# A change to a kernel

A Trainium2 kernel in raw Bass. Each change is traced through the code before it is run; then its result is given, and at the end why.

## The inputs

From the reference program:

~~~python
kernel_name = 'mk_gnn_ffn_d2_gnn_r16_1f9b7b'
~~~

The reference program's inputs, by name, type and shape:

~~~text
x: float32 [625, 768]
src: int32 [10000]
dst: int32 [10000]
edge_type_34: int32 [10000]
L0_gnn_W1: float32 [768, 768]
L0_gnn_a_src1: float32 [8, 96]
L0_gnn_a_dst1: float32 [8, 96]
L0_gnn_b1: float32 [768]
L0_gnn_W2: float32 [768, 768]
L0_gnn_a_src2: float32 [1, 768]
L0_gnn_a_dst2: float32 [1, 768]
L0_gnn_b2: float32 [768]
L0_ffn_router_w: float32 [8, 768]
L0_ffn_w1: float32 [8, 768, 192]
L0_ffn_b1: float32 [8, 192]
L0_ffn_w2: float32 [8, 192, 768]
L0_ffn_b2: float32 [8, 768]
L1_gnn_W_rel: float32 [34, 768, 768]
L1_gnn_W_root: float32 [768, 768]
L1_gnn_b_rgcn: float32 [768]
L1_gnn_W_gcn: float32 [768, 768]
L1_gnn_b_gcn: float32 [768]
L1_ffn_router_w: float32 [8, 768]
L1_ffn_probe_w: float32 [24, 768]
L1_ffn_router_emb: float32 [8, 24]
L1_ffn_fatigue: float32 [8]
L1_ffn_energy: float32 [8]
L1_ffn_w_fast1: float32 [8, 768, 192]
L1_ffn_w_slow1: float32 [8, 768, 192]
L1_ffn_h_fast1: float32 [8, 768, 192]
L1_ffn_m_gate1: float32 [8]
L1_ffn_b1: float32 [8, 192]
L1_ffn_w_fast2: float32 [8, 192, 768]
L1_ffn_w_slow2: float32 [8, 192, 768]
L1_ffn_h_fast2: float32 [8, 192, 768]
L1_ffn_m_gate2: float32 [8]
L1_ffn_b2: float32 [8, 768]
~~~

## The kernel

This version passes the check below. Parts that the changes do not touch are left out, as marked.

~~~python
import concourse.bass as bass
from concourse import mybir
from contextlib import ExitStack, contextmanager
FP32, FP16, BF16, I32 = (mybir.dt.float32, mybir.dt.float16, mybir.dt.bfloat16, mybir.dt.int32)
ALU = mybir.AluOpType
ACT = mybir.ActivationFunctionType
AX = mybir.AxisListType
N, C = 625, 768
E_EDGES = 10000
P, NT = 125, 5
PP = P + 1
KC = C // 128
HC = C // 2
EP, EJ = 125, 80
REL = 34
W_SCALE = 64.0
T1 = REL + E_EDGES // 128
# ... lines 18 to 20 left out
HOTS = 8
PREFIX_AT = 24
NEG = -1.0e30
HALF = 313
XW = 2 * HALF
# ... lines 26 to 29 left out
AHEAD = 4
EXP, F, FT = 8, 192, 12
class Tally:
    def __init__(self, sem):
        self.sem, self.base, self.n = sem, 0, 0
    def value(self):
        return self.base + self.n
    def up(self, ins, k=1):
        ins.then_inc(self.sem, k)
        self.n += k
        return ins
    @contextmanager
    def loop(self, i, per, times, first=0):
        start = self.n - first * per
        self.base, self.n = i * per + start, 0
        yield
        assert self.n == per, (self.n, per)
        self.base, self.n = 0, start + per * times
def chain(eng, tally):
    def link(ins):
        tally.up(ins)
        eng.wait_ge(tally.sem, tally.value())
    return link
def bc(ap, shape):
    return ap.to_broadcast(shape)
class Core:
    def __init__(self, nc, ctx, ins, out):
        self.nc, self.ctx, self.ins, self.out = nc, ctx, ins, out
        self.sems = []
        self.dve_chain = Tally(self.sem("dve_chain"))
        self.act_chain = Tally(self.sem("act_chain"))
        self.pool_chain = Tally(self.sem("pool_chain"))
        self.sems = []
    def sem(self, name):
        handle = self.nc.alloc_semaphore(name)
        self.sems.append(handle)
        return handle
    def end_phase(self):
        self.nc.clear_and_free_semaphores(self.sems)
        self.nc.all_engine_barrier()
        self.sems = []
    def sb(self, name, shape, dt, ctx=None):
        return (ctx or self.ctx).enter_context(self.nc.sbuf_tensor(name, shape, dt))
    def pb(self, name, shape, dt=FP32, ctx=None):
        return (ctx or self.ctx).enter_context(self.nc.psum_tensor(name, shape, dt))
def edge_phase(K):
    nc, ins = K.nc, K.ins
    with ExitStack() as ctx:
        sb = lambda n, s, d: K.sb(n, s, d, ctx)
        edges_in = sb("edges_in", [EP, 3, EJ], I32)
        srcf, dstf, etf, key = (sb(n, [EP, EJ], FP32) for n in ("srcf", "dstf", "etf", "key"))
        record = K.table["record"]
        empty = sb("empty", [128, 4 * T1], FP32)
        zero = sb("zero", [128, 1], FP32)
        zero16 = sb("zero16", [EP, 512], FP16)
        iota_n = sb("iota_n", [EP, N], FP16)
        iota_t = sb("iota_t", [128, T1], FP32)
        iota_g = sb("iota_g", [128, REL], FP32)
        lane = K.table["lane"]
        tri = sb("tri", [EP, EP], FP32)
        ones = sb("ones", [EP, 128], FP32)
        GJ = REL * EJ
        R, notR, same, first = (sb(n, [EP, GJ], FP16) for n in ("R", "notR", "same", "first"))
        Rkey, lastkey, cmp_ = (sb(n, [EP, GJ], FP32) for n in ("Rkey", "lastkey", "cmp_"))
        S = sb("S", [EP, 2, GJ], FP32)
        rowcnt = sb("rowcnt", [EP, 2, REL], FP32)
# ... lines 96 to 101 stand in the diff
        oh_s = sb("oh_s", [EP, HOTS, N], FP16)
        oh_d = sb("oh_d", [EP, HOTS, N], FP16)
        c3 = sb("c3", [128, T1 * REL], FP32)
        relf = K.table["relf"]
# ... lines 106 to 116 stand in the diff
            acc = K.pb("acc", [128, 8, 512], FP32, pctx)
            REST = N - 512
            def count_piece(i, piece):
                if piece == 0:
# ... lines 121 to 126 stand in the diff
                for a, name in ((1, "dst"), (0, "src"), (2, "edge_type_34")):
                    eng.dma_start(edges_in[:, a, :], ins[name].rearrange("(p j) -> p j", j=EJ)).then_inc(s["edges_loaded"], 16)
                eng.dma_start(K.x[:, :, :], ins["x"].rearrange("(i p) c -> p i c", p=P)).then_inc(s["x_loaded"], 16)
                eng.wait_ge(s["consts_ready"], 10)
# ... lines 131 to 137 stand in the diff
                ready = s["consts_ready"]
                eng.sem_inc(s["hots_free"], HOTS)
                eng.iota(iota_n[:, :], pattern=[[1, N]], base=0, channel_multiplier=0, allow_small_or_imprecise_dtypes=True).then_inc(ready, 1)
                eng.memset(zero16[:, :], 0.0).then_inc(ready, 1)
                eng.memset(zero[:, :], 0.0).then_inc(ready, 1)
                eng.iota(iota_g[:, :], pattern=[[1, REL]], base=0, channel_multiplier=0, allow_small_or_imprecise_dtypes=True).then_inc(ready, 1)
                eng.iota(iota_t[:, :], pattern=[[1, T1]], base=0, channel_multiplier=0, allow_small_or_imprecise_dtypes=True).then_inc(ready, 1)
                eng.iota(lane[:, :], pattern=[[0, 1]], base=N, channel_multiplier=1, allow_small_or_imprecise_dtypes=True).then_inc(ready, 1)
                eng.memset(empty[:, :], 0.0).then_inc(ready, 1)
                eng.memset(ones[:, :], 1.0).then_inc(ready, 1)
                link = chain(eng, K.pool_chain)
                link(eng.memset(tri[:, :], 1.0))
                link(eng.memset(K.ident[:, :], 0.0))
                link(eng.memset(K.below[:, :], 1.0))
                eng.affine_select(out=tri[:, :], in_=tri[:, :], compare_op=ALU.is_gt, fill=0.0, base=0,
                                  pattern=[[1, EP]], channel_multiplier=-1).then_inc(ready, 1)
                eng.affine_select(out=K.ident[:, :], in_=K.ident[:, :], compare_op=ALU.not_equal, fill=1.0, base=0,
                                  pattern=[[1, 128]], channel_multiplier=-1).then_inc(ready, 1)
                eng.affine_select(out=K.below[:, :], in_=K.below[:, :], compare_op=ALU.is_gt, fill=0.0, base=0,
                                  pattern=[[-1, 128]], channel_multiplier=1).then_inc(ready, 1)
                eng.wait_ge(s["emptied"], 16)
                eng.wait_ge(s["ranks_ready"], 1)
                scatter_records(K, eng, s["tabled"], 0, TABLED_FIRST)
                eng.wait_ge(s["tabled"], 16 * TABLED_FIRST)
            @block.vector
            def _(eng):
                link = chain(eng, K.dve_chain)
                def hots(a, b):
                    for j in range(a, b):
                        u = j % HOTS
                        eng.wait_ge(s["hots_free"], j + 1)
                        eng.tensor_scalar(oh_s[:, u, :], iota_n[:, :], srcf[:, j:j + 1], None, ALU.is_equal)
                        eng.tensor_scalar(oh_d[:, u, :], iota_n[:, :], dstf[:, j:j + 1], None, ALU.is_equal).then_inc(s["hots_ready"], 1)
                g2 = lambda a: a[:, :].rearrange("p (g j) -> p g j", j=EJ)
                eb = lambda a: bc(a[:, :].unsqueeze(1), [EP, REL, EJ])
                ib = bc(iota_g[0:EP, :].unsqueeze(2), [EP, REL, EJ])
                zb = bc(zero[0:EP, :], [EP, GJ])
                eng.wait_ge(s["edges_loaded"], 48)
                eng.wait_ge(s["consts_ready"], 11)
                link(eng.tensor_copy(dstf[:, :], edges_in[:, 1, :]))
                link(eng.tensor_copy(srcf[:, :], edges_in[:, 0, :]))
                link(eng.tensor_copy(etf[:, :], edges_in[:, 2, :]))
                link(eng.tensor_tensor(g2(R), eb(etf), ib, ALU.is_equal))
                hots(0, HOTS)
                link(eng.tensor_copy(K.ident16[:, :], K.ident[:, :]))
                link(eng.tensor_scalar(record[:, :, 0], srcf[:, :], 1.0, None, ALU.add))
                link(eng.tensor_scalar(record[:, :, 1], dstf[:, :], 1.0, None, ALU.add))
                link(eng.scalar_tensor_tensor(key[:, :], etf[:, :], 1024.0, record[:, :, 1], ALU.mult, ALU.add))
                link(eng.tensor_scalar(notR[:, :], R[:, :], -1.0, 1.0, ALU.mult, ALU.add))
                link(eng.tensor_tensor(g2(Rkey), g2(R), eb(key), ALU.mult))
                hots(HOTS, HOTS + 3)
                link(eng.tensor_tensor_scan(lastkey[:, :], notR[:, :], Rkey[:, :], -1.0, ALU.mult, ALU.add))
                hots(HOTS + 3, HOTS + 7)
                link(eng.memset(same[:, 0:1], 0.0))
                link(eng.tensor_tensor(same[:, 1:GJ], lastkey[:, 0:GJ - 1], Rkey[:, 1:GJ], ALU.is_equal))
                link(eng.tensor_tensor(first[:, :], R[:, :], same[:, :], ALU.subtract))
                hots(HOTS + 7, HOTS + 10)
                link(eng.tensor_tensor_scan(S[:, 0, :], first[:, :], zb, 0.0, ALU.add, ALU.add))
                hots(HOTS + 10, HOTS + 13)
                link(eng.tensor_tensor_scan(S[:, 1, :], same[:, :], zb, 0.0, ALU.add, ALU.add))
                last = S[:, :, :].rearrange("p a (g j) -> p a g j", j=EJ)[:, :, :, EJ - 1]
# ... lines 199 to 207 stand in the diff
                link(eng.scalar_tensor_tensor(d["nt"][:, :], d["fits"][:, :], 1.0, total[:, 1, :], ALU.is_lt, ALU.mult))
                link(eng.tensor_tensor(d["nt"][:, :], d["nt"][:, :], total[:, 0, :], ALU.add))
                link(eng.tensor_scalar(d["nt"][:, :], d["nt"][:, :], 127.0, 128.0, ALU.add, ALU.max))
                link(eng.tensor_copy(nti[:, :], d["nt"][:, :]))
                link(eng.tensor_scalar(nti[:, :], nti[:, :], 7, None, ALU.logical_shift_right))
# ... lines 213 to 219 stand in the diff
                link(eng.tensor_tensor(before[:, 1, :], before[:, 1, :], d["c"][0:EP, :], ALU.mult))
                link(eng.scalar_tensor_tensor(k[0:EP, :], k[0:EP, :], 512.0, before[:, 1, :], ALU.mult, ALU.add))
                link(eng.scalar_tensor_tensor(k[0:EP, :], d["fits"][0:EP, :], 256.0, k[0:EP, :], ALU.mult, ALU.add))
                over_g = lambda a: bc(a[0:EP, :].unsqueeze(2), [EP, REL, EJ])
                ranks = [S[:, a, :].rearrange("p (g j) -> p g j", j=EJ) for a in range(2)]
                link(eng.tensor_tensor(g2(cmp_), ranks[1], over_g(d["c"]), ALU.mult))
                link(eng.scalar_tensor_tensor(g2(cmp_), ranks[0], 512.0, g2(cmp_), ALU.mult, ALU.add))
                link(eng.tensor_tensor(g2(cmp_), g2(cmp_), over_g(k), ALU.add))
                hots(PREFIX_AT + 4, PREFIX_AT + 8)
                link(eng.tensor_tensor(cmp_[:, :], cmp_[:, :], R[:, :], ALU.mult))
                link(eng.tensor_reduce(code[:, :], g2(cmp_).rearrange("p g j -> p j g"), AX.X, ALU.add))
                link(eng.tensor_copy(codei[:, :], code[:, :]))
                link(eng.tensor_scalar(parti[:, :], codei[:, :], 9, None, ALU.logical_shift_right))
                link(eng.tensor_copy(place[:, :], parti[:, :]))
                link(eng.tensor_scalar(parti[:, :], parti[:, :], 7, 7, ALU.logical_shift_right, ALU.logical_shift_left))
                link(eng.tensor_copy(beside[:, :], parti[:, :]))
                link(eng.tensor_scalar(parti[:, :], codei[:, :], 255, None, ALU.bitwise_and))
                link(eng.tensor_copy(code[:, :], parti[:, :]))
                link(eng.tensor_tensor(beside[:, :], beside[:, :], code[:, :], ALU.add))
                link(eng.tensor_scalar(beside[:, :], beside[:, :], float(128 * T1 - 1), None, ALU.add))
                link(eng.tensor_scalar(parti[:, :], codei[:, :], 256, 8, ALU.bitwise_and, ALU.logical_shift_right))
                link(eng.tensor_copy(code[:, :], parti[:, :]))
                link(eng.tensor_tensor(second[:, :], second[:, :], code[:, :], ALU.mult))
                link(eng.tensor_tensor(beside[:, :], beside[:, :], place[:, :], ALU.subtract))
                link(eng.tensor_tensor(beside[:, :], beside[:, :], second[:, :], ALU.mult))
                eng.tensor_tensor(rowi[:, :], place[:, :], beside[:, :], ALU.add).then_inc(s["ranks_ready"], 1)
                hots(PREFIX_AT + 8, EJ)
# ... lines 247 to 255 stand in the diff
                link(eng.tensor_scalar(relf[:, :], relf[:, :], float(REL - 1), None, ALU.min))
                link(eng.memset(firstf[:, 0:1], 1.0))
                link(eng.tensor_tensor(firstf[:, 1:T1], relf[:, 1:T1], relf[:, 0:T1 - 1], ALU.not_equal))
                link(eng.tensor_copy(K.rel_row[:, :], relf[0:1, :]))
                link(eng.scalar_tensor_tensor(firstf[:, :], relf[:, :], float(REL - 1), firstf[:, :], ALU.is_lt, ALU.mult))
                link(eng.tensor_scalar(livef[:, 0:TURNS], iota_t[0:1, 0:TURNS], float(UN), d["tin"][0:1, REL - 1:REL], ALU.mult, ALU.is_lt))
                link(eng.tensor_reduce(livef[:, TURNS:TURNS + 1], livef[:, 0:TURNS], AX.X, ALU.add))
                link(eng.tensor_copy(K.live_row[:, :], livef[:, :]))
                link(eng.tensor_copy(reli[:, :], relf[:, :]))
                link(eng.tensor_scalar(reli[:, :], reli[:, :], 1, None, ALU.bitwise_and))
                link(eng.tensor_copy(tmp[:, :], reli[:, :]))
                link(eng.tensor_scalar(tmp[:, :], tmp[:, :], -1.0, 2.0, ALU.mult, ALU.add))
                link(eng.tensor_tensor(firstf[:, :], firstf[:, :], tmp[:, :], ALU.mult))
                link(eng.tensor_copy(K.first_row[:, :], firstf[0:1, :]))
                for i in range(NT):
                    eng.wait_ge(s["ct_stored"], i + 1)
                    link(eng.tensor_scalar(K.maskT[:, i, :], CT[:, i, :], 0.0, NEG, ALU.is_equal, ALU.mult))
                link(eng.tensor_reduce(K.deg[:, :], CT[:, :, :], AX.X, ALU.add))
            @block.scalar
            def _(eng):
                eng.wait_ge(s["products_done"], 1)
                for i in range(NT):
                    for piece in range(2 if i < NT - 1 else 1):
                        a, cols = count_piece(i, piece)
                        eng.copy(K.counts[:, i, cols], a).then_inc(s["counts_stored"], 1)
                for i in range(NT):
                    eng.wait_ge(s["transposed"], i + 1)
                    eng.copy(CT[:, i, :], acc[0:P, 2 * (i % 2):2 + 2 * (i % 2), :].rearrange("p b n -> p (b n)")[:, 0:N]).then_inc(s["ct_stored"], 1)
            @block.tensor
            def _(eng):
                kw = dict(skip_group_check=True)
                eng.wait_ge(s["consts_ready"], 11)
                def zeros(banks, m, start, stop):
                    for b in banks:
                        last = eng.matmul(acc[0:m, b, :], zero16[:, 0:m], zero16[:, :], start=start, stop=stop, **kw)
                    return last
                def column(j, u):
                    eng.wait_ge(s["hots_ready"], j + 1)
                    if isinstance(j, int):
# ... lines 295 to 320 stand in the diff
                    if i >= 2:
                        eng.wait_ge(s["ct_stored"], i - 1)
                    for k in range(NT):
                        flat = acc[0:P, 2 * (i % 2):2 + 2 * (i % 2), :].rearrange("p b n -> p (b n)")
                        lo, hi = k * P, (k + 1) * P
                        src = K.counts[:, k, i * P:(i + 1) * P]
                        if hi <= 512:
                            last = eng.transpose(flat[:, lo:hi], src, K.ident[0:P, 0:P])
                        else:
                            c = 512 - lo
                            eng.matmul(flat[:, lo:512], src, K.ident[0:P, 0:c], start=True, stop=True)
                            last = eng.matmul(flat[:, 512:hi], src, K.ident[0:P, c:P], start=True, stop=True)
                    last.then_inc(s["transposed"], 1)
def scatter_records(K, eng, done, first, end):
    for j in range(first, end):
        eng.indirect_dma_start(out=K.slot_dram, out_offset=bass.IndirectOffsetOnAxis(ap=K.table["rowi"][:, j:j + 1], axis=0),
                               in_=K.table["record"][:, j, :], in_offset=None).then_inc(done, 16)
def turn_tables(K, eng, loaded, turned_ps):
    eng.wait_ge(loaded, 16)
    for a in range(2):
        for b in range(2):
            at = (a * 2 + b) * T1
            last = eng.transpose(turned_ps[:, at:at + T1], K.table["tables"][:, a, :, b], K.ident[0:T1, 0:T1])
    return last
def slot_columns(K, eng, link, turned, turned_ps):
    slots, none, tmp, relf, lane = (K.table[n] for n in ("slots", "none", "tmp", "relf", "lane"))
    link(eng.memset(K.slot_idx[:, T1:T1 + AHEAD, 0], 0))
    link(eng.memset(K.slot_idx[:, T1:T1 + AHEAD, 1], 2 * N))
    link(eng.memset(K.dst_col[:, T1:T1 + AHEAD, :], -1.0))
    link(eng.memset(K.dst16[:, T1:T1 + AHEAD], -1.0))
    link(eng.memset(K.row_base[:, T1:T1 + AHEAD], 0.0))
    link(eng.memset(K.row_move[:, T1:T1 + AHEAD], 0.0))
    eng.wait_ge(turned, 1)
    link(eng.tensor_copy(slots[:, :, :, :].rearrange("p a b t -> p (a b t)"), turned_ps))
    link(eng.tensor_scalar(none[:, :, :], slots[:, :, 0, :], 0.0, None, ALU.is_equal))
    link(eng.tensor_scalar(K.slot_idx[:, 0:T1, 0], slots[:, 0, 0, :], 1.0, 0.0, ALU.subtract, ALU.max))
    link(eng.scalar_tensor_tensor(tmp[:, :], none[:, 1, :], 2.0 * N, slots[:, 1, 0, :], ALU.mult, ALU.add))
    link(eng.tensor_scalar(K.slot_idx[:, 0:T1, 1], tmp[:, :], 1.0, None, ALU.subtract))
    link(eng.tensor_scalar(K.dst_col[:, 0:T1, 0], slots[:, 0, 1, :], 1.0, None, ALU.subtract))
    link(eng.scalar_tensor_tensor(tmp[:, :], none[:, 1, :], -1.0, slots[:, 1, 1, :], ALU.mult, ALU.add))
    link(eng.tensor_scalar(K.dst_col[:, 0:T1, 1], tmp[:, :], 1.0, None, ALU.subtract))
    link(eng.tensor_copy(K.dst16[:, 0:T1], K.dst_col[:, 0:T1, 0]))
    link(eng.tensor_scalar(tmp[:, :], none[:, 0, :], lane[:, :], None, ALU.mult))
# ... lines 364 to 371 stand in the diff
    def gather_inv(u):
        eng.indirect_dma_start(out=got[:, u:u + 1], out_offset=None, in_=K.qinv_dram,
                               in_offset=bass.IndirectOffsetOnAxis(ap=pair[:, u:u + 1], axis=0)).then_inc(s["gathered_%d" % u], 16)
    eng.tensor_copy(pair[:, :], K.slot_pair[:, start:start + IDX_BUFS]).then_inc(s["pair_ready"], 1)
    eng.wait_ge(s["pair_ready"], 1)
    for u in range(IDX_BUFS):
        gather_inv(u)
    times = (end - start) // IDX_BUFS
    with eng.Fori(1, times) as i:
        for u in range(IDX_BUFS):
            t = i * IDX_BUFS + (start + u)
            eng.wait_ge(s["gathered_%d" % u], i * 16)
            eng.tensor_copy(K.slot_inv[:, bass.ds(t, 1)], got[:, u:u + 1])
            eng.tensor_copy(pair[:, u:u + 1], K.slot_pair[:, bass.ds(t, 1)]).then_inc(s["pair_ready"], 1)
            eng.wait_ge(s["pair_ready"], i * IDX_BUFS + (u + 2 - IDX_BUFS))
            eng.nop(nofuse=True)
            gather_inv(u)
    for u in range(IDX_BUFS):
        eng.wait_ge(s["gathered_%d" % u], times * 16)
        eng.tensor_copy(K.slot_inv[:, end + u:end + u + 1], got[:, u:u + 1])
class Transposed:
    def __init__(self, K, name, src, xT, parts, psum, norm=None, halves=None):
        self.K, self.src, self.xT, self.parts, self.psum, self.norm, self.halves = K, src, xT, parts, psum, norm, halves
        self.s = {n: K.sem(name + "_" + n) for n in ("var_ready", "sd_ready", "rows_ready", "hi_ready", "lo_ready", "transposed", "copied_even", "copied_odd")}
        if norm:
            self.stats, self.mv, self.sd = norm["stats"], norm["mv"], norm["sd"]
    def _view(self, i):
        p = self.psum[i % 2][:, :, 0:KC * PP].rearrange("p a (k n) -> p a k n", n=PP)[:, :, :, 0:P]
        return self.xT[:, :, :, i * P:(i + 1) * P], p
    def _copy(self, eng, i):
        self_s = self.s
        out, src = self._view(i)
        eng.wait_ge(self_s["transposed"], i + 1)
        for a in range(2):
            if i % 2:
                last = eng.tensor_copy(out[:, a], src[:, a])
            else:
                last = eng.copy(out[:, a], src[:, a])
        last.then_inc(self_s[("copied_even", "copied_odd")[i % 2]], 1)
    def vector(self, eng):
        K, s = self.K, self.s
        link = chain(eng, K.dve_chain)
        if self.norm:
            for i in range(NT):
                for h in range(2):
                    eng.bn_stats(self.stats[:, i, h, :], K.x[:, i, h * HC:(h + 1) * HC])
            link(eng.memset(self.xT[:, :, :, N:XW], 0.0))
            for i in range(NT):
                last = eng.bn_aggr(self.mv[:, i, :], self.stats[:, i, :, :].rearrange("p a b -> p (a b)"))
            link(last)
            eng.tensor_scalar(self.sd[:, :], self.mv[:, :, 1], 1e-5, None, ALU.add).then_inc(s["var_ready"], 1)
            eng.wait_ge(s["sd_ready"], 1)
            link(eng.reciprocal(self.sd[:, :], self.sd[:, :]))
        else:
            link(eng.memset(self.xT[:, :, :, N:XW], 0.0))
        def add_halves(i):
            loads, other = self.halves
            eng.wait_ge(loads[i], 64)
            eng.tensor_tensor(self.src[:, i, :], self.src[:, i, :], other[:, i, :], ALU.add).then_inc(s["rows_ready"], 1)
        if self.halves:
            add_halves(0)
        for i in range(NT):
            if self.halves and i + 1 < NT:
                add_halves(i + 1)
            if self.norm:
                eng.tensor_scalar(self.src[:, i, :], K.x[:, i, :], self.mv[:, i, 0:1], self.sd[:, i:i + 1], ALU.subtract, ALU.mult
# ... lines 438 to 443 left out
        K, s = self.K, self.s
# ... lines 445 to 457 left out
        K, s = self.K, self.s
# ... lines 459 to 470 left out
class Weights:
    def __init__(self, K, name, dram, stage, parts, group=2):
        self.K, self.dram, self.stage, self.parts = K, dram, stage, parts
# ... lines 474 to 486 left out
    def scalar(self, eng):
        for k in range(self.chunks):
            self.loaded(eng, k)
            eng.activation(self.parts[:, 0, k, :], self.stage[:, k, :], ACT.Copy, scale=W_SCALE).then_inc(self.s_hi, 1)
    def vector(self, eng, first=0, end=None):
        for k in range(first, end or self.chunks):
            eng.wait_ge(self.s_hi, k + 1)
            eng.scalar_tensor_tensor(self.parts[:, 1, k, :], self.stage[:, k, :], W_SCALE, self.parts[:, 0, k, :],
# ... lines 495 to 497 left out
def three_products(eng, out_halves, xh, xl, wh, wl, first, last, **kw):
    ins = None
    for x, ws in ((xh, (wh, wl)), (xl, (wh,))):
        for w in ws:
            for h, out in enumerate(out_halves):
                n = out.shape[-1]
                ins = eng.matmul(out, x, w[:, h * n:(h + 1) * n], start=first and x is xh and w is wh,
                                 stop=last and x is xl, **kw)
    return ins
def project_tiles(eng, psum, xT, W, waits, done, free=None, free_base=0):
    for i in range(NT):
# ... lines 509 to 511 left out
        tok = slice(i * P, (i + 1) * P)
# ... lines 513 to 521 left out
def gat_project(K, name, B, src, norm, w, a_src, a_dst, heads, ch, h_sb):
    nc = K.nc
    with ExitStack() as ctx:
# ... lines 525 to 568 left out
        def _(eng):
            T.scalar(eng)
            W.scalar(eng)
            for i in range(NT):
                eng.wait_ge(s["projected"], i + 1)
                for b in range(2):
# ... lines 575 to 580 left out
                    last = eng.activation(out, ps, ACT.Copy, scale=1.0 / W_SCALE)
# ... lines 582 to 595 left out
def gat_attend(K, name, B, heads, ch, h_sb, finish):
    nc = K.nc
    pair = min(heads, 2)
    with ExitStack() as ctx:
        psum = K.pb(name + "_ps", [128, 8, 512], FP32, ctx)
        flat = lambda b: psum[:, b:b + 2, :].rearrange("p b n -> p (b n)")
        row = lambda b: flat(b)[0:P, 0:N]
# ... lines 603 to 606 left out
        junk = B["parts"][:, :, :, :].bitcast(BF16).rearrange("p i a c -> p (i a c)")[:, 0:NT * N].rearrange("p (i n) -> p i n", n=N)
# ... lines 608 to 615 left out
        def turns(eng, step, tally=None, per=0):
# ... lines 617 to 634 left out
        def _(eng):
# ... lines 636 to 668 left out
            def normalise(h, b):
# ... lines 670 to 672 left out
                link(eng.reciprocal(rec[:, :], rec[:, :]))
                cols = slice(h * ch, (h + 1) * ch) if isinstance(h, int) else bass.ds(h * ch, ch)
                eng.tensor_tensor(B["g"][:, :, cols], sums[b][:, :, 0:ch], bc(rec[:, :].unsqueeze(2), [P, NT, ch]), ALU.mult
# ... lines 676 to 780 left out
def gat_phase(K):
    nc, ins = K.nc, K.ins
    with ExitStack() as ctx:
        sb = lambda n, s, d: K.sb(n, s, d, ctx)
        B = {
# ... lines 786 to 790 left out
            "max_cur": sb("max_cur", [P, 2, NT], FP32), "rec": sb("rec", [P, NT], FP32), "rows": sb("spread", [P, 2, 2, N], FP32), "bias": sb("bias", [P, C], FP32), "g": sb("g", [P, NT, C], FP32),
            "t1": sb("t1", [P, 2, N], FP32), "arg": sb("arg", [P, 2, N], FP32), "ex": sb("ex", [P, 2, N], FP32),
# ... lines 793 to 796 left out
        B["prob"] = [a[:, 0:NT * N].rearrange("p (k n) -> p k n", n=N) for a in (
# ... lines 798 to 817 left out
        def residual(eng, link, s, psum):
# ... lines 819 to 821 left out
            for i in range(NT):
# ... lines 823 to 825 left out
                link(eng.reciprocal(rec[:, i:i + 1], rec[:, i:i + 1]))
# ... lines 827 to 831 left out
def ffn_phase(K, layer):
# ... lines 833 to 837 left out
    with ExitStack() as ctx:
        sb = lambda n, s, d: K.sb("f%d_%s" % (layer, n), s, d, ctx)
# ... lines 840 to 854 left out
        wTf = early[0:EXP, 4 * C:4 * C + 2 * N].bitcast(FP32)
# ... lines 856 to 933 left out
        def _(eng):
            link = chain(eng, K.dve_chain)
            def cut(c):
                eng.wait_ge(s["w_hi"], c + 1)
                eng.scalar_tensor_tensor(w_all[:, 1, c, :], stage[:, c % 4, :], W_SCALE, w_all[:, 0, c, :], ALU.mult, ALU.subtract
# ... lines 939 to 942 left out
            eng.scalar_tensor_tensor(rT[:, 1, :, :], rps, W_SCALE, rT[:, 0, :, :], ALU.mult, ALU.subtract).then_inc(s["rt_lo"], 1)
            eng.wait_ge(s["small_loaded"], small_loads)
            link(eng.tensor_scalar(b2p[:, 0, :], b2[:, :], W_SCALE, None, ALU.mult))
            link(eng.scalar_tensor_tensor(b2p[:, 1, :], b2[:, :], W_SCALE, b2p[:, 0, :], ALU.mult, ALU.subtract))
            if layer == 1:
# ... lines 948 to 951 left out
                link(eng.reciprocal(en[:, :, 3], en[:, :, 3]))
# ... lines 953 to 957 left out
            link(eng.tensor_scalar(lg[:, :, :], psum[0:P, 1, 0:NT * NR].rearrange("p (i r) -> p i r", r=NR), 1.0 / W_SCALE, None, ALU.mult))
            eng.wait_ge(s["pool_ready"], pool_ready)
            logit = lg[:, :, 0:EXP]
            if layer == 1:
# ... lines 962 to 967 left out
                link(eng.reciprocal(tok[:, :, 1], tok[:, :, 1]))
# ... lines 969 to 991 left out
            link(eng.reciprocal(wk[:, :, 0], wk[:, :, 0]))
# ... lines 993 to 999 left out
            link(eng.tensor_copy(wTf[:, :], psum[0:EXP, 2:4, :].rearrange("p b n -> p (b n)")[:, 0:N]))
            link(eng.memset(wT[:, :, N:XW], 0.0))
            link(eng.tensor_copy(wT[:, 0, 0:N], wTf[:, :]))
            link(eng.tensor_tensor(wT[:, 1, 0:N], wTf[:, :], wT[:, 0, 0:N], ALU.subtract))
# ... lines 1004 to 1007 left out
        def _(eng):
            def cut(c):
                eng.wait_ge(s_up[c % 4], 16 * (c // 4 + 1))
                eng.activation(w_all[:, 0, c, :], stage[:, c % 4, :], ACT.Copy, scale=W_SCALE).then_inc(s["w_hi"], 1)
# ... lines 1012 to 1014 left out
            eng.activation(rT[:, 0, :, :], rps, ACT.Copy, scale=W_SCALE).then_inc(s["rt_hi"], 1)
# ... lines 1016 to 1028 left out
        def _(eng):
# ... lines 1030 to 1037 left out
            for i in range(NT):
                tok_ = slice(i * P, (i + 1) * P)
# ... lines 1040 to 1050 left out
        with ExitStack() as main_ctx:
# ... lines 1052 to 1058 left out
            up = [psum[:, 2 * b:2 * b + 2, 0:HALF] for b in range(2)]
            wbc = [psum[:, 4 + 2 * b:6 + 2 * b, 0:HALF] for b in range(2)]
# ... lines 1061 to 1073 left out
            def _(eng):
                with eng.Fori(0, FT // per_turn) as j:
                    for v in range(per_turn):
                        u, f = v % 2, j * per_turn + v
                        if u == 1:
# ... lines 1079 to 1084 left out
                            eng.activation(w_down[:, 0, bass.ds(c, 1), :].rearrange("p a n -> p (a n)"), stage[:, (base + slot) * per, :], ACT.Copy,
                                           scale=W_SCALE).then_inc(s["cut_hi"], 1)
                        eng.wait_ge(s["up_ready"], f + 1)
                        eng.activation(halves(h[:, u, :]), up[u], ACT.Gelu if layer == 0 else ACT.Relu,
                                       bias=b1[:, bass.ds(f, 1)], scale=1.0 / W_SCALE).then_inc(s["h_ready"], 1)
# ... lines 1090 to 1092 left out
            def _(eng):
                link = chain(eng, K.dve_chain)
                def merge(c, slot):
                    eng.wait_ge(s_down[slot], (c - slot) * (8 * per) + 16 * per)
                    a, b, h_ = (stage[:, slot * per + n, :] for n in range(3))
                    for t in range(2):
                        cols = slice(t * C, (t + 1) * C)
                        last = eng.scalar_tensor_tensor(a[:, cols], b[:, cols], mg2[:, bass.ds(c * 2 + t, 1)], a[:, cols], ALU.mult, ALU.add)
                    link(last)
                    eng.tensor_tensor(a, a, h_, ALU.add).then_inc(s["merged"], 1)
                def cut_lo(c, slot):
                    part = [w_down[:, a, bass.ds(c, 1), :].rearrange("p a n -> p (a n)") for a in range(2)]
                    eng.wait_ge(s["cut_hi"], c + 1)
                    eng.scalar_tensor_tensor(part[1], stage[:, (base + slot) * per, :], W_SCALE, part[0], ALU.mult, ALU.subtract).then_inc(s["cut_lo"], 1)
# ... lines 1107 to 1121 left out
                for i in range(NT):
                    eng.wait_ge(s["down_ready"], i + 1)
                    for hh in range(2):
                        xs = K.x[:, i, hh * HC:(hh + 1) * HC]
                        last = eng.scalar_tensor_tensor(xs, psum[0:P, 2 * (i % 2) + hh, 0:HC], 1.0 / W_SCALE, xs, ALU.mult, ALU.add)
# ... lines 1127 to 1131 left out
            def _(eng):
                with eng.Fori(0, FT // 2) as j:
                    for u in range(2):
                        f = j * 2 + u
                        eng.wait_ge(s["up_free"], f + 1)
                        for a in range(2):
                            for hh in range(2):
                                eng.matmul(wbc[u][:, hh, :], sel[:, bass.ds(f * 128, 128)], wT[:, a, hh * HALF:(hh + 1) * HALF],
                                           start=a == 0, stop=a == 1)
                        for k in range(KC):
                            for wa, xs in ((0, (0, 1)), (1, (0,))):
                                w = w_up[:, wa, k, bass.ds(f * 128, 128)]
                                for xa in xs:
                                    for hh in range(2):
                                        last = eng.matmul(up[u][:, hh, :], w, xT[:, xa, k, hh * HALF:(hh + 1) * HALF],
# ... lines 1147 to 1150 left out
                for i in range(NT):
                    if i >= 2:
                        eng.wait_ge(s["down_free"], i - 1)
                    tok_ = slice(i * P, (i + 1) * P)
# ... lines 1155 to 1165 left out
def project_block(K, name, src, norm, xT, parts, W, out, sync, vector, beside, gpsimd):
    with ExitStack() as ctx:
# ... lines 1168 to 1189 left out
        def _(eng):
# ... lines 1191 to 1193 left out
            for i in range(NT):
                eng.wait_ge(s["projected"], i + 1)
                for b in range(2):
                    last = eng.activation(out[:, i, b * HC:(b + 1) * HC], pO[i % 2][0:P, b, 0:HC], ACT.Copy, scale=1.0 / W_SCALE)
# ... lines 1198 to 1205 left out
class MergedFirst:
    def __init__(self, K, stage):
        self.K, self.stage = K, stage
# ... lines 1209 to 1236 left out
    def cut_lo(self, eng, c):
        eng.wait_ge(self.s_hi, c + 1)
        eng.scalar_tensor_tensor(self.parts[:, 1, c, :], self.slot(c)[:, 0, :], W_SCALE, self.parts[:, 0, c, :], ALU.mult, ALU.subtract
                                 ).then_inc(self.s_lo, 1)
    def scalar(self, eng, c):
        eng.wait_ge(self.s_merged, c + 1)
        eng.activation(self.parts[:, 0, c, :], self.slot(c)[:, 0, :], ACT.Copy, scale=W_SCALE).then_inc(self.s_hi, 1)
def relation_phase(K, wstage, wring, rows_a, rows_b, h1, w_gcn, merged, load_sums):
    nc, ins = K.nc, K.ins
    w_rel = ins["L1_gnn_W_rel"]
    with ExitStack() as ctx:
        sb = lambda n, s, d: K.sb(n, s, d, ctx)
        rows = (rows_a, rows_b)
        rowsT = sb("r_rowsT", [128, 2, 2, KC, 128], FP16)
        S = sb("r_S", [128, 2, 2, 128], FP16)
        earlier = sb("r_earlier", [128, 128], FP16)
# ... lines 1253 to 1281 left out
        def _(eng):
            eng.dma_start(K.acc_dram[0][0:N, :].rearrange("(i p) c -> p i c", p=P), h1[:, :, :]).then_inc(s["seeded"], 16)
# ... lines 1284 to 1286 left out
            with eng.Fori(1, REL // 2) as i:
# ... lines 1288 to 1290 left out
            eng.wait_ge(s["w_lo"], REL - 1)
            w_gcn.sync(eng)
            eng.wait_ge(s["w_lo"], REL)
# ... lines 1294 to 1299 left out
        def _(eng):
            def gather(t, b):
# ... lines 1302 to 1306 left out
                eng.indirect_dma_start(out=rows[1][:, b, :], out_offset=None, in_=K.xn_dram,
                                       in_offset=bass.IndirectOffsetOnAxis(ap=gcol[:, b, 1:2], axis=0),
                                       bounds_check=N - 1, oob_is_err=False).then_inc(gathered[b], 16)
# ... lines 1310 to 1339 left out
        def _(eng):
            def cut(slot):
                for k in range(KC):
                    eng.activation(wring[:, slot, 0, k, :], wstage[:, slot, k, :], ACT.Copy, scale=W_SCALE).then_inc(s["w_hi"], 1)
# ... lines 1344 to 1351 left out
            def step(t, u, first):
                hi(t + 1, (u + 1) % 2, not (first and u == 0))
                flag = number(eng, K.first_row, t, 2)
                for slot in range(2):
                    with eng.If(flag == slot + 1):
                        rel = number(eng, K.rel_row, t, REL - 1)
# ... lines 1358 to 1374 left out
        def _(eng):
            def cut(slot, hi_from):
                for k in range(KC):
                    eng.wait_ge(s["w_hi"], hi_from + (k + 1))
                    ins_ = eng.scalar_tensor_tensor(wring[:, slot, 1, k, :], wstage[:, slot, k, :], W_SCALE, wring[:, slot, 0, k, :],
# ... lines 1380 to 1386 left out
            def select(t, u, free):
# ... lines 1388 to 1391 left out
                eng.tensor_scalar(S[:, b, 0, :], row, entry(K.dst_col, t, 0), None, ALU.is_equal)
                eng.tensor_scalar(S[:, b, 1, :], row, entry(K.dst_col, t, 1), None, ALU.is_equal).then_inc(s["select_ready"], 1)
# ... lines 1394 to 1404 left out
            def step(t, u, first):
# ... lines 1406 to 1408 left out
                for slot in range(2):
                    with eng.If(flag == slot + 1):
                        rel = number(eng, K.rel_row, t, REL - 1)
# ... lines 1412 to 1419 left out
        def _(eng):
# ... lines 1421 to 1438 left out
            def step(t, u, first):
                b = (u + 1) % UN
                turn = 32 * (1 + (u + 1) // UN) if first else (t - u) * (32 // UN) + 32 * (1 + (u + 1) // UN)
                rel = number(eng, K.rel_row, t, REL - 1)
# ... lines 1443 to 1460 left out
def gcn_phase(K, h1, halves, xT, parts, W, z, dinv, bias, merged):
    with ExitStack() as ctx:
# ... lines 1463 to 1496 left out
        def _(eng):
# ... lines 1498 to 1503 left out
            link(eng.reciprocal(dinv[:, 0, :], dinv[:, 0, :]))
            eng.tensor_scalar(dinv[:, 1, :], dinv[:, 0, :], 1.0 / W_SCALE, None, ALU.mult).then_inc(s["dinv_ready"], 1)
# ... lines 1506 to 1533 left out
def rgcn_phase(K):
    nc, ins = K.nc, K.ins
    with ExitStack() as ctx:
        sb = lambda n, s, d: K.sb("q_" + n, s, d, ctx)
# ... lines 1538 to 1548 left out
        def store_rows(eng, T, s):
# ... lines 1550 to 1552 left out
            eng.dma_start(K.acc_dram[0][N:N + 128, :], nothing[:, 0:C]).then_inc(s["dumped"], 16)
# ... lines 1554 to 1583 left out
_OUTS = [((N, C), "float32")]
# ... lines 1585 to 1591 left out
def build(nc, ins, out):
    with ExitStack() as ctx:
        K = Core(nc, ctx, ins, out)
        K.x = K.sb("x", [P, NT, C], FP32)
        K.ident = K.sb("ident", [128, 128], FP32)
        K.ident16 = K.sb("ident16", [128, 128], FP16)
        K.below = K.sb("below", [128, 128], FP16)
        K.graph = K.sb("graph", [128, 3 * NT * N + 1], BF16)
        K.counts = K.graph[0:P, 0:2 * NT * N].bitcast(FP32).rearrange("p (i n) -> p i n", n=N)
        K.maskT = K.graph[0:P, 2 * NT * N:3 * NT * N].rearrange("p (i n) -> p i n", n=N)
        K.deg = K.sb("deg", [P, NT], FP32)
        K.slot_idx = K.sb("slot_idx", [128, T1 + AHEAD, 2], I32)
        K.dst_col = K.sb("dst_col", [128, T1 + AHEAD, 2], FP32)
        K.dst16 = K.sb("dst16", [128, T1 + AHEAD], FP16)
        K.row_base = K.sb("row_base", [128, T1 + AHEAD], FP32)
        K.row_move = K.sb("row_move", [128, T1 + AHEAD], FP32)
        K.slot_inv = K.sb("slot_inv", [128, IDX_BUFS + T1], FP32)
        K.slot_pair = K.sb("slot_pair", [128, T1], I32)
        K.pair_col = K.sb("pair_col", [128, IDX_BUFS], I32)
        K.inv_col = K.sb("inv_col", [128, IDX_BUFS], FP32)
        K.rel_row = K.sb("rel_row", [1, T1], I32)
        K.live_row = K.sb("live_row", [1, T1 // UN + 1], I32)
        K.first_row = K.sb("first_row", [1, T1], I32)
        K.slot_dram = nc.dram_tensor("slot_dram", (2 * T1 * 128, 2), FP32).ap()
        K.qinv_dram = nc.dram_tensor("qinv_dram", (REL * N, 1), FP32).ap()
        K.acc_dram = [nc.dram_tensor("acc_dram%d" % a, (6 * 128, C), FP32).ap() for a in range(2)]
        K.xn_dram = nc.dram_tensor("xn_dram", (N, 2 * C), FP16).ap()
        with ExitStack() as early:
            K.table = {n: K.sb("table_" + n, shape, dt, early) for n, shape, dt in (
                ("record", [EP, EJ, 2], FP32), ("rowi", [EP, EJ], I32), ("relf", [128, T1], FP32), ("lane", [128, 1], FP32),
                ("tables", [T1, 2, 128, 2], FP32), ("slots", [128, 2, 2, T1], FP32), ("none", [128, 2, T1], FP32), ("tmp", [128, T1], FP32))}
# ... lines 1623 to 1653 left out
~~~

## The check

Each version is built for the chip and then run in the instruction-level simulator with its race detector on. The run must end, and the outputs must be finite and agree with the reference within bounds. A version can fail by a data race, a semaphore race, a deadlock, NaN or inf, wrong values, a read of memory that it has not written, or a refusal by the build. The simulator fills memory that was never written with NaN and refuses most reads of bytes that still belong to an earlier tile. The race detector takes semaphore waits and drains, with what follows from them, as order. Queue order serves between TensorE's matmuls and transposes, except in the row-tile case below; on another engine it does not order a compute instruction's write after an earlier compute instruction's read, whatever the distance. It also counts as data races, when nothing orders them, two engines on one PSUM bank and 32-partition quadrant, reads included; two matmuls from different row tiles of one tiling mode into one bank and quadrant; and two Pool instructions in which different Q7 cores both read or both write the same 16 partitions, the cores being counted from each operand's start partition. A wait on an engine's compute instruction covers its earlier compute instructions. Most reads of SBUF or PSUM bytes last written under another tensor's name are refused, padding included.

## Change 1, to the kernel above

~~~diff
--- before.py
+++ after.py
@@ -96,6 +96,7 @@
         nti = sb("nti", [128, REL], I32)
         d = {n: sb(n, [128, REL], FP32) for n in ("nt", "tiles", "tin", "tex", "fits", "c", "k")}
         before = sb("before", [EP, 2, REL], FP32)
+        total_ = sb("total", [128, 2, REL], FP32)
         code, second, place, beside = (sb(n, [EP, EJ], FP32) for n in ("code", "second", "place", "beside"))
         codei, parti = (sb(n, [EP, EJ], I32) for n in ("codei", "parti"))
         rowi = K.table["rowi"]
@@ -106,11 +107,11 @@
         livef = sb("livef", [1, TURNS + 1], FP32)
         firstf = sb("firstf", [128, T1], FP32)
         tmp = sb("tmp", [128, T1], FP32)
-        qinv = sb("qinv", [P, NT, REL], FP32)
+        qinv = sb("qinv", [REL, N], FP32)
         CT = sb("CT", [P, NT, N], FP32)
         reli = sb("reli", [128, T1], I32)
         s = {n: K.sem("e_" + n) for n in (
-            "edges_loaded", "x_loaded", "consts_ready", "rowcnt_ready", "prefix_ready", "ranks_ready",
+            "edges_loaded", "x_loaded", "consts_ready", "rowcnt_ready", "prefix_ready", "prefix_taken", "ranks_ready",
             "products_done", "counts_stored", "rest_stored", "hots_ready", "hots_free", "transposed",
             "ct_stored", "qinv_ready", "qinv_stored", "emptied", "tabled")}
         with ExitStack() as pctx:
@@ -121,6 +122,9 @@
                     return acc[0:P, i, :], slice(0, 512)
                 b, o = (5, i * REST) if i < 4 else (6, 0)
                 return acc[0:P, b, o:o + REST], slice(512, N)
+            def relation_piece(piece):
+                b, o = ((6, REST), (7, 196))[piece]
+                return acc[0:REL, b, o:o + HALF - 1 + piece], slice(piece * (HALF - 1), (HALF - 1) + piece * HALF)
             block = ctx.enter_context(nc.Block())
             @block.sync
             def _(eng):
@@ -131,7 +135,7 @@
                 eng.dma_start(K.slot_dram.rearrange("(p a) b -> p (a b)", p=128), empty[:, :]).then_inc(s["emptied"], 16)
                 eng.wait_ge(s["x_loaded"], 16)
                 eng.wait_ge(s["qinv_ready"], 1)
-                eng.dma_start(K.qinv_dram.rearrange("(i p r) a -> p i (r a)", p=P, r=REL), qinv[:, :, :]).then_inc(s["qinv_stored"], 16)
+                eng.dma_start(K.qinv_dram.rearrange("(r n) a -> r (n a)", r=REL), qinv[:, :]).then_inc(s["qinv_stored"], 16)
                 eng.wait_ge(s["qinv_stored"], 16)
             @block.gpsimd
             def _(eng):
@@ -199,9 +203,12 @@
                 link(eng.tensor_copy(rowcnt[:, :, 0:1], last[:, :, 0:1]))
                 eng.tensor_tensor(rowcnt[:, :, 1:REL], last[:, :, 1:REL], last[:, :, 0:REL - 1], ALU.subtract).then_inc(s["rowcnt_ready"], 1)
                 hots(HOTS + 13, PREFIX_AT + 4)
+                eng.wait_ge(s["prefix_ready"], 1)
+                eng.tensor_copy(total_[:, :, :].rearrange("p a g -> p (a g)"), acc[:, 7, 128:128 + 2 * REL])
+                eng.tensor_copy(before[:, :, :].rearrange("p a g -> p (a g)"), acc[0:EP, 7, 0:2 * REL]).then_inc(s["prefix_taken"], 1)
+                eng.wait_ge(s["prefix_taken"], 1)
                 link(eng.tensor_reduce(second[:, :], g2(same).rearrange("p g j -> p j g"), AX.X, ALU.add))
-                eng.wait_ge(s["prefix_ready"], 1)
-                total = acc[:, 7, 128:128 + 2 * REL].rearrange("p (a g) -> p a g", a=2)
+                total = total_[:, :, :]
                 k = d["k"]
                 link(eng.tensor_scalar(d["fits"][:, :], total[:, 1, :], 128.0, None, ALU.is_le))
                 link(eng.tensor_scalar(d["c"][:, :], d["fits"][:, :], -511.0, 512.0, ALU.mult, ALU.add))
@@ -213,7 +220,6 @@
                 link(eng.tensor_copy(d["tiles"][:, :], nti[:, :]))
                 link(eng.tensor_tensor_scan(d["tin"][:, :], d["tiles"][:, :], bc(zero[:, :], [128, REL]), 0.0, ALU.add, ALU.add))
                 link(eng.tensor_tensor(d["tex"][:, :], d["tin"][:, :], d["tiles"][:, :], ALU.subtract))
-                link(eng.tensor_copy(before[:, :, :].rearrange("p a g -> p (a g)"), acc[0:EP, 7, 0:2 * REL]))
                 link(eng.tensor_tensor(before[:, :, 1:REL], before[:, :, 1:REL], last[:, :, 0:REL - 1], ALU.subtract))
                 link(eng.tensor_scalar(k[0:EP, :], d["tex"][0:EP, :], 128.0, 1.0, ALU.mult, ALU.subtract))
                 link(eng.tensor_tensor(k[0:EP, :], k[0:EP, :], before[:, 0, :], ALU.add))
@@ -247,9 +253,11 @@
                 eng.wait_ge(s["products_done"], 1)
                 a, cols = count_piece(NT - 1, 1)
                 eng.tensor_copy(K.counts[:, NT - 1, cols], a).then_inc(s["rest_stored"], 1)
-                link(eng.tensor_scalar(qinv[:, :, :], acc[0:P, 6, REST:REST + NT * REL].rearrange("p (i r) -> p i r", r=REL), 1.0, W_SCALE,
-                                       ALU.max, ALU.mult))
-                eng.reciprocal(qinv[:, :, :], qinv[:, :, :]).then_inc(s["qinv_ready"], 1)
+                for piece in range(2):
+                    a, cols = relation_piece(piece)
+                    last = eng.tensor_scalar(qinv[:, cols], a, 1.0, W_SCALE, ALU.max, ALU.mult)
+                link(last)
+                eng.reciprocal(qinv[:, :], qinv[:, :]).then_inc(s["qinv_ready"], 1)
                 tg = c3[:, :].rearrange("p (t g) -> p t g", g=REL)
                 link(eng.tensor_tensor(tg, bc(iota_t[:, :].unsqueeze(2), [128, T1, REL]), bc(d["tin"][:, :].unsqueeze(1), [128, T1, REL]), ALU.is_ge))
                 link(eng.tensor_reduce(relf[:, :], tg, AX.X, ALU.add))
@@ -295,26 +303,30 @@
                         onehot = R[:, :].rearrange("p (g j) -> p g j", j=EJ)[:, :, j]
                     else:
                         onehot = R[:, :].rearrange("p (g j) -> p g j", j=EJ)[:, :, bass.ds(j, 1)].rearrange("p g a -> p (g a)")
+                    for piece in range(2):
+                        a, cols = relation_piece(piece)
+                        eng.matmul(a, onehot, oh_d[:, u, cols], start=False, stop=False, **kw)
                     for t in range(NT):
                         tile = slice(t * P, (t + 1) * P)
-                        at = REST + t * REL
-                        eng.matmul(acc[0:P, 6, at:at + REL], oh_d[:, u, tile], onehot, start=False, stop=False, **kw)
-                        for piece in range(2):
+                        for piece in (1, 0):
                             a, cols = count_piece(t, piece)
                             last = eng.matmul(a, oh_s[:, u, tile], oh_d[:, u, cols], start=False, stop=False, **kw)
                     last.then_inc(s["hots_free"], 1)
                 zeros(range(7), P, True, False)
+                zeros((7,), 128, True, False)
                 for j in range(PREFIX_AT):
                     column(j, j % HOTS)
                 eng.wait_ge(s["rowcnt_ready"], 1)
                 each = rowcnt[:, :, :].rearrange("p a g -> p (a g)")
-                eng.matmul(acc[0:EP, 7, 0:2 * REL], tri[:, :], each, start=True, stop=True)
-                eng.matmul(acc[:, 7, 128:128 + 2 * REL], ones[:, :], each, start=True, stop=True).then_inc(s["prefix_ready"], 1)
+                eng.matmul(acc[0:EP, 7, 0:2 * REL], tri[:, :], each, start=False, stop=False, **kw)
+                eng.matmul(acc[:, 7, 128:128 + 2 * REL], ones[:, :], each, start=False, stop=False, **kw).then_inc(s["prefix_ready"], 1)
+                eng.wait_ge(s["prefix_taken"], 1)
                 with eng.Fori(PREFIX_AT // HOTS, EJ // HOTS) as i:
                     for u in range(HOTS):
                         column(i * HOTS + u, u)
                 zeros(range(6), P, False, True)
-                zeros((6,), P, False, True).then_inc(s["products_done"], 1)
+                zeros((6,), P, False, True)
+                zeros((7,), 128, False, True).then_inc(s["products_done"], 1)
                 eng.wait_ge(s["counts_stored"], 2 * NT - 1)
                 eng.wait_ge(s["rest_stored"], 1)
                 for i in range(NT):
@@ -364,8 +376,8 @@
     link(eng.tensor_tensor(tmp[:, :], tmp[:, :], none[:, 0, :], ALU.add))
     link(eng.tensor_tensor(K.row_base[:, 0:T1], K.dst_col[:, 0:T1, 0], tmp[:, :], ALU.add))
     link(eng.tensor_scalar(K.row_move[:, 0:T1], K.row_base[:, 0:T1], -1.0, lane[:, :], ALU.mult, ALU.add))
-    link(eng.tensor_scalar(tmp[:, :], K.dst_col[:, 0:T1, 0], 0.0, float(REL), ALU.max, ALU.mult))
-    link(eng.tensor_tensor(tmp[:, :], tmp[:, :], relf[:, :], ALU.add))
+    link(eng.tensor_scalar(tmp[:, :], K.dst_col[:, 0:T1, 0], 0.0, None, ALU.max))
+    link(eng.scalar_tensor_tensor(tmp[:, :], relf[:, :], float(N), tmp[:, :], ALU.mult, ALU.add))
     link(eng.tensor_copy(K.slot_pair[:, :], tmp[:, :]))
 def gather_inverse_counts(K, eng, s, start, end):
     pair, got = K.pair_col, K.inv_col
~~~

### Trace

1. The diff in order.
 - New SBUF tensor `total_` [128, 2, 34] FP32.
 - `qinv` goes from [125, 5, 34] to [34, 625]. Semaphore `prefix_taken` is added.
 - `relation_piece` places relation counts in PSUM banks 6 and 7.
 - The `qinv_dram` store becomes relation-major.
 - DVE copies `total_` and `before` out of bank 7, increments `prefix_taken` and waits for it. The later `before` copy goes.
 - `qinv` is computed from two PSUM pieces.
 - PE: two relation matmuls per column replace five, and the piece order is (1, 0). Bank 7 is zeroed first, the prefix matmuls lose their start and stop, a wait on `prefix_taken` is added, and a bank 7 closing matmul carries `products_done`.
 - `slot_pair` becomes relf * N + max(dst, 0).

2. Ranges of `relation_piece`. REST = 113 and HALF = 313. Piece 0 is bank 6, columns 113 to 425, width 312, nodes 0:312. Piece 1 is bank 7, columns 196 to 509, width 313, nodes 312:625. `count_piece(4, 1)` holds bank 6 columns 0:113. The prefix results hold bank 7 columns 0:68 and 128:196. All are disjoint and each stays within 512 columns, so no overlap exists.

3. Operands of the relation matmul. The stationary operand is `onehot` [125, 34], FP16, step 80 elements, partition from dim 0. The moving operand is `oh_d[:, u, cols]`, 312 or 313 FP16 columns. The output is 34 partitions starting at 0. Entry [r, n] is the sum over edges of R[e, r] * oh_d[e, n], the transpose of the former result. The contraction spans 125 partitions from 0, as for the count matmuls, so no second row tile appears. The dynamic form with `bass.ds(j, 1)` also gives 34 elements of step 80. Legal.

4. Written bits in bank 7. Does a start=False prefix matmul land on garbage? `zeros((7,), 128, True, False)` runs before any column: it writes 0 on 128 partitions and 512 columns and sets all the bits. The Trainium skill's PSUM page says a matmul without `first_mm` adds where the bit is set. The prefix matmuls therefore add to 0 at columns 0:68 and 128:196. Had they kept start=True they would have cleared the bits of the relation piece in progress; with start=False columns 196:509 keep their partial sums. `zero16[:, 0:128]` lies within 512 columns and is covered by `consts_ready` 11 (eight plain increments and three selects). The sums are right.

5. Is the DVE read of bank 7 ordered against PE? PE runs columns 0 to 23, all touching bank 7, then the two prefix matmuls, with `prefix_ready` on the second. DVE waits for `prefix_ready` 1, copies 128 partitions of 68 columns, copies 125 partitions of 68 columns, and increments `prefix_taken` on the second copy. PE issues `eng.wait_ge(s["prefix_taken"], 1)` before column 24. A wait on the second copy covers the first. Both directions are ordered.

6. Does that wait close a cycle? DVE before it has passed `hots(21, 28)`. The last of these, j = 27, needs `hots_free` 28 = 8 + 20 columns. PE needs `hots_ready` 24 for column 23 and `rowcnt_ready`, which DVE increments before `hots(21, 28)`. Earlier, j = 20 needs 21 = 8 + 13 columns, and PE has 20 hots for those. After j = 27, DVE needs only `prefix_ready`, which depends on 24 columns, all fed. DVE then gives `prefix_taken` with no further demand on columns. The next, `hots(28, 32)`, starts at `hots_free` 29 = 8 + 21, already met by 24 columns; j = 31 needs 24 columns. In the loop j = 32 needs 33 = 8 + 25, met as PE runs column 24. The last, j = 79, needs 72 columns. No cycle.

7. Reads on DVE. `total_` and `before` are read by linked operations after DVE's own wait on `prefix_taken`, so the same-engine read-after-write is covered. `before` is written whole (2 * 34 = 68 columns) before `before[:, :, 1:REL]` is altered in place. `rowcnt` is used by PE only as before. Moving the copy earlier removes nothing between that wrote `before`.

8. Mid-group read: the prefix is read while the group has stop=False. The PSUM page says hardware allows a synchronised read of a partial sum, and `last_mm` has no observable effect. Whether the builder objects is not settled by a printed line; `**kw` now carries `skip_group_check=True` on both matmuls. This stays a residual doubt.

9. End of products. PE issues zeros on banks 0 to 5, then 6, then 7, with `products_done` on bank 7. TensorE matmuls complete in order. Then ScalarE reads banks 0 to 5 (pieces 0 in banks 0 to 4, pieces 1 of tiles 0 to 3 in bank 5). DVE reads bank 6 for `count_piece(4, 1)` and `relation_piece(0)`, and bank 7 for piece 1. Transposes later write only banks 0 to 3, after `counts_stored` 9. Is piece 0 of bank 6 still being read then? Possibly, but no PE write goes to bank 6 or 7 in the printed transposes. No collision.

10. `hots_free` is on the last count matmul, t = 4 piece 0, after the relation matmuls, so slot u is reused only after every read of it.

11. `qinv`: two `tensor_scalar` writes to disjoint columns, `link(last)` waits for the second and so covers the first, then `reciprocal` increments `qinv_ready`. SP waits for that and stores 34 rows of 625 at r * 625 + n. 34 * 625 = 21250 matches the DRAM tensor. All 21250 entries are written.

12. Index: relf is clipped to 33, tmp is at least 0 and at most 624, so the maximum is 33 * 625 + 624 = 21249, in bounds and exact in fp32. The pair (relation, dst) matches the new layout. `link` orders tmp between the two steps. `gather_inv` takes this `slot_pair`; no other printed reader of `qinv_dram` uses the old layout.

13. Space: `qinv` grows from 680 to 2500 bytes and `total_` adds 544, so 2364 bytes. The printed edge phase tensors come to about 140 KB plus about 46 KB of persistent and table tensors, well under 208 KiB. `prefix_taken` is one more semaphore in K.sems, cleared at the phase end with the rest.

14. Weighing: the riskiest new access is the relation accumulation in bank 7 beside DVE's prefix read; `eng.wait_ge(s["prefix_taken"], 1)` and the start=False flags after the initial zeroing close it. Only the read of an unstopped group leaves a doubt about a builder rule. The forecast is a pass.

Verdict before the run: it passes the check (chance of passing: 87 in 100).

### Result

The version passed the check. It also gave the right result on a Trainium2 chip.

## Why change 1 passed

A near version failed with a data race:

~~~text
PsumBankConflict: PSUM bank conflict (core 0): DVE READ(acc) and the earlier PE WRITE(acc) both use PSUM bank 7, partitions 0-31, and nothing orders them: the earlier instruction is PE instruction #312 and engine DVE is only synchronized with PE instructions through #298.
Prior Instruction I-1041 :  PE Matmult out=[dt.float32@acc_set+3780:[[4096, 34], [1, 313]]] in=[dt.float16@oh_d_set+937:[[5000, 125], [1, 313]], dt.float16@R_set:R[PE_tmp_1038][[2720, 125], [80, 34]]] start_tensor_calc=False stop_tensor_calc=False tile_size=(128, 64) tile_position=(0, 0) 
[cut]
~~~

From that version to this one (the hunks that bear on the fault; one other is left out):

~~~diff
--- before.py
+++ after.py
@@ -97,4 +97,5 @@
         d = {n: sb(n, [128, REL], FP32) for n in ("nt", "tiles", "tin", "tex", "fits", "c", "k")}
         before = sb("before", [EP, 2, REL], FP32)
+        total_ = sb("total", [128, 2, REL], FP32)
         code, second, place, beside = (sb(n, [EP, EJ], FP32) for n in ("code", "second", "place", "beside"))
         codei, parti = (sb(n, [EP, EJ], I32) for n in ("codei", "parti"))
@@ -111,5 +112,5 @@
         reli = sb("reli", [128, T1], I32)
         s = {n: K.sem("e_" + n) for n in (
-            "edges_loaded", "x_loaded", "consts_ready", "rowcnt_ready", "prefix_ready", "ranks_ready",
+            "edges_loaded", "x_loaded", "consts_ready", "rowcnt_ready", "prefix_ready", "prefix_taken", "ranks_ready",
             "products_done", "counts_stored", "rest_stored", "hots_ready", "hots_free", "transposed",
             "ct_stored", "qinv_ready", "qinv_stored", "emptied", "tabled")}
@@ -203,7 +204,10 @@
                 eng.tensor_tensor(rowcnt[:, :, 1:REL], last[:, :, 1:REL], last[:, :, 0:REL - 1], ALU.subtract).then_inc(s["rowcnt_ready"], 1)
                 hots(HOTS + 13, PREFIX_AT + 4)
+                eng.wait_ge(s["prefix_ready"], 1)
+                eng.tensor_copy(total_[:, :, :].rearrange("p a g -> p (a g)"), acc[:, 7, 128:128 + 2 * REL])
+                eng.tensor_copy(before[:, :, :].rearrange("p a g -> p (a g)"), acc[0:EP, 7, 0:2 * REL]).then_inc(s["prefix_taken"], 1)
+                eng.wait_ge(s["prefix_taken"], 1)
                 link(eng.tensor_reduce(second[:, :], g2(same).rearrange("p g j -> p j g"), AX.X, ALU.add))
-                eng.wait_ge(s["prefix_ready"], 1)
-                total = acc[:, 7, 128:128 + 2 * REL].rearrange("p (a g) -> p a g", a=2)
+                total = total_[:, :, :]
                 k = d["k"]
                 link(eng.tensor_scalar(d["fits"][:, :], total[:, 1, :], 128.0, None, ALU.is_le))
@@ -217,5 +221,4 @@
                 link(eng.tensor_tensor_scan(d["tin"][:, :], d["tiles"][:, :], bc(zero[:, :], [128, REL]), 0.0, ALU.add, ALU.add))
                 link(eng.tensor_tensor(d["tex"][:, :], d["tin"][:, :], d["tiles"][:, :], ALU.subtract))
-                link(eng.tensor_copy(before[:, :, :].rearrange("p a g -> p (a g)"), acc[0:EP, 7, 0:2 * REL]))
                 link(eng.tensor_tensor(before[:, :, 1:REL], before[:, :, 1:REL], last[:, :, 0:REL - 1], ALU.subtract))
                 link(eng.tensor_scalar(k[0:EP, :], d["tex"][0:EP, :], 128.0, 1.0, ALU.mult, ALU.subtract))
@@ -310,11 +313,13 @@
                             last = eng.matmul(a, oh_s[:, u, tile], oh_d[:, u, cols], start=False, stop=False, **kw)
                     last.then_inc(s["hots_free"], 1)
-                zeros(range(8), P, True, False)
+                zeros(range(7), P, True, False)
+                zeros((7,), 128, True, False)
                 for j in range(PREFIX_AT):
                     column(j, j % HOTS)
                 eng.wait_ge(s["rowcnt_ready"], 1)
                 each = rowcnt[:, :, :].rearrange("p a g -> p (a g)")
-                eng.matmul(acc[0:EP, 7, 0:2 * REL], tri[:, :], each, start=True, stop=True)
-                eng.matmul(acc[:, 7, 128:128 + 2 * REL], ones[:, :], each, start=True, stop=True).then_inc(s["prefix_ready"], 1)
+                eng.matmul(acc[0:EP, 7, 0:2 * REL], tri[:, :], each, start=False, stop=False, **kw)
+                eng.matmul(acc[:, 7, 128:128 + 2 * REL], ones[:, :], each, start=False, stop=False, **kw).then_inc(s["prefix_ready"], 1)
+                eng.wait_ge(s["prefix_taken"], 1)
                 with eng.Fori(PREFIX_AT // HOTS, EJ // HOTS) as i:
                     for u in range(HOTS):
~~~

The change puts `relation_piece(1)` into bank 7, columns 196 to 508, beside the prefix results that DVE reads. PE writes that bank in every column, so a later read would meet a write.

DVE now copies both prefix results straight after `prefix_ready`, the second copy with `.then_inc(s["prefix_taken"], 1)`. PE runs `eng.wait_ge(s["prefix_taken"], 1)` before its loop. The check's text gives the rule: two engines on one bank and quadrant must be ordered, reads included. The skill's PSUM page calls this a real hardware error.

The near version lacked that wait and read bank 7 through `total` and the late `before` copy. Its message names a relation matmul at `acc_set+3780`, which is 7 * 512 + 196, with a dynamic `R` operand, so it belongs to the loop. DVE was synchronized only through PE #298, likely the second prefix matmul; the exact DVE read is cut off.

That version's prefix matmuls also had `start=True`. By the PSUM page this clears bank 7's written bits, so the next relation matmul would overwrite the first 24 columns' sums. Here `start=False` adds onto zeros written on 128 partitions.

The trace in hindsight. The forecast was right. Step 5 decided it, with step 4 for the written bits and step 6 showing that the new wait closes no cycle. Step 13 is false in "`total_` adds 544, so 2364 bytes": 2 * 34 * 4 is 272 bytes per partition, and with 1820 for `qinv` the growth is 2092. Its conclusion on space still stands. The doubt in step 8, whether reading a group before its stop is refused, is settled by the pass only for this kernel, where every matmul into bank 7 carries `skip_group_check=True`; the chip's right result agrees with the PSUM page. Step 14 names the pair of accesses that raced in the near version, the relation accumulation in bank 7 beside DVE's prefix read, and step 5 gives the ordering that prevents the race.

To carry over. When an accumulation is moved into a PSUM bank that another engine reads midway, check that the writer waits for that engine's last read of the bank, and that no matmul with `start=True` falls inside the open accumulation.
